# Decoder layer: multi-level gated attention, cross-attention, mixture-of-experts feed-forward

A Trainium2 kernel in raw Bass, and a series of changes to it. Each change is traced through the code, then its result is given.

The kernel runs over groups of four sequences and, inside each group, over heads numbered `n = i * H + h`. For each head PE projects into PSUM banks, ACT and Pool move and scale the results into buffers doubled by head parity, and PE forms seven levels of key-query products while DVE decays `qk_dec` between levels. DVE masks the products in `bank_lo` and `bank_hi` and sums them into `blocks`, which ACT expands into `attnT` for the product with the values. Cross-attention and the expert layers of one group are interleaved with the heads of the next, and part of the last group's share runs in two halves. Semaphores that only count upward order the engines, with most wait values computed from the head or group index.

## The inputs

The reference program's inputs, by name, type and shape:

~~~text
x: float32 [16, 128, 256]
ctx_1024: float32 [16, 128, 256]
L0_attn_Wq: float32 [256, 1024]
L0_attn_Wk: float32 [256, 1024]
L0_attn_Wv: float32 [256, 1024]
L0_attn_Wg: float32 [256, 1024]
L0_attn_Wo: float32 [1024, 256]
L0_xattn_W: float32 [256, 256]
L0_ffn_gate_w: float32 [8, 256]
L0_ffn_down_w: float32 [8, 64, 256]
L0_ffn_down_b: float32 [8, 64]
L0_ffn_up_w: float32 [8, 256, 64]
L0_ffn_up_b: float32 [8, 256]
~~~

## The kernel

This version passes the check below. Parts that the changes do not touch are left out, as marked.

~~~python
from contextlib import ExitStack
import numpy as np
import concourse.bass as bass
from concourse import mybir
P = 128
F32 = mybir.dt.float32
F32R = mybir.dt.float32r
U32 = mybir.dt.uint32
ALU = mybir.AluOpType
ACT = mybir.ActivationFunctionType
AX = mybir.AxisListType.X
LN_EPS = 1e-5
NORM_EPS = 1e-12
TOPW_EPS = 1e-8
LEVELS = 7
BLOCK = 32
OUTER = LEVELS - 1
INNER = 5
def shape_constants(sequences):
    ident = np.eye(P, dtype=np.float32)
    s = np.arange(P)[:, None] % BLOCK
    t = np.arange(BLOCK)[None, :]
    owned = [s == t] + [((s >> (l + 1)) == (t >> (l + 1))) & ((s >> l) % 2 == 0) & ((t >> l) % 2 == 1)
                        for l in range(INNER)]
    owned = np.stack([np.tile(m, (1, sequences)) for m in owned], axis=1).astype(np.float32)
    experts = np.broadcast_to(np.arange(8, dtype=np.float32), (P, 8)).copy()
    return ident, owned, experts
def decoder_kernel(nc, x, ctx, ctxT, wq, wk, wv, wg, wo, xwT, gateT, downT, down_b, up, up_b,
                   ident_c, owned_c, experts_c, out):
    B, T, D = x.shape
    H = wq.shape[1] // P
    KC = D // P
    GB = 4
    NG = B // GB
    N = GB * T
    E = gateT.shape[1]
    EJ = downT.shape[1] // P
    assert T == P and D == 256 and N == 512 and E == 8
    with ExitStack() as stack:
        def sb(name, shape, dt=F32):
            return stack.enter_context(nc.sbuf_tensor(name, shape, dt))
        def bank(name):
            return stack.enter_context(nc.psum_tensor(name, [P, 512], F32))
        def sem(name):
            return stack.enter_context(nc.semaphore(name))
        HI, LO = 0, 1
# ... lines 47 to 56 left out
        N_IN = GB * BLOCK
# ... lines 58 to 68 left out
        mean_var = sb("mean_var", [P, GB, 2])
        var_eps = sb("var_eps", [P, GB])
        rstd = sb("rstd", [P, GB])
        xn = sb("xn", [P, GB, D])
        xnT = sb("xnT", [P, 2, KC, N], F32R)
        alpha = sb("alpha", [P, 2, N])
        q_raw = sb("q_raw", [P, 2, N])
        qk_dec = sb("qk_dec", [P, 2, 2, N])
        self_diag = sb("self_diag", [P, 2 * GB, BLOCK])
        spans = sb("spans", [P, N])
        self_sq = sb("self_sq", [P, 2 * GB])
        norm_sq = sb("norm_sq", [P, 2, GB])
        rnorm = sb("rnorm", [P, 2, 2, GB])
        v_raw = sb("v_raw", [P, 2, GB, 2, P])
        v_sb = sb("v_sb", [P, 2, GB, P])
        by_level = sb("by_level", [P, 1 + INNER, GB, BLOCK])
        blocks = sb("blocks", [P, GB, BLOCK])
        attnT = sb("attnT", [P, GB, T])
        o_sb = sb("o_sb", [P, GB, P])
        oT_sb = sb("oT_sb", [P, H, N])
        x_mid = sb("x_mid", [P, GB, D])
        projT = sb("projT", [P, KC, GB, T])
        row_max = sb("row_max", [P, GB])
        neg_max = sb("neg_max", [P, GB])
        prob_sum = sb("prob_sum", [P, GB])
        prob_rsum = sb("prob_rsum", [P, GB])
        pooled = sb("pooled", [P, KC, GB])
        gated = sb("gated", [P, KC, GB, E])
        logits = sb("logits", [P, GB, E])
        gate_max = sb("gate_max", [P, GB])
        gate_exp = sb("gate_exp", [P, GB, E])
        gate_sum = sb("gate_sum", [P, GB])
        top_val = sb("top_val", [P, GB, 8])
        top_idx = sb("top_idx", [P, GB, 8], U32)
        top_num = sb("top_num", [P, GB, 8])
        is_first = sb("is_first", [P, GB, E])
# ... lines 105 to 120 left out
        DOWN = 4
# ... lines 122 to 150 left out
        def fills(i, f):
            if isinstance(i, int) and i == 0:
                return 0 if f <= XT1 else 1
            left_out = 0
            if isinstance(i, int) and i == NG:
                left_out = 7 if f == UPB else 6
            return 11 * i - 9 + f // 2 - left_out
        def norms_done(i, k):
            if isinstance(i, int) and i == 0:
                return 0
            return 3 * i - 2 + k
        (MM_WO, MM_X2T, MM_SCORES, MM_PT, MM_AV, MM_X3T) = range(1, 7)
        (TO_X2T, TO_PROBS, TO_PT, TO_X3T) = range(1, 5)
        (AT_MID, AT_STATS, AT_MEAN, AT_VAR, AT_XN, AT_MAX, AT_NEG_MAX, AT_RSUM,
         AT_MID2, AT_STATS2, AT_MEAN2, AT_VAR2, AT_XN2, AT_POOLED, AT_X3T) = range(1, 16)
        half_bank = ((bank_k, bank_q), (bank_lo, bank_hi))
        def positive(engine, s, value):
            if not isinstance(value, int) or value > 0:
                engine.wait_ge(s, value)
        def view(tensor, start, dims):
            whole = tensor[:]
            return bass.AP(whole.tensor, whole.offset + start, [list(whole.ap[0])] + dims)
        SMALL = 11
        N_W, N_C = 16 * 6, 16 * 2
        block = stack.enter_context(nc.Block())
        @block.sync
        def _(sp):
            def load_x(i):
                sp.dma_start(x_next[:], x[bass.ts(i, GB)].rearrange("b t d -> t b d")).then_inc(x_in, 16)
            def load_ctxT(i):
                for c in range(KC):
                    sp.dma_start(ctxT_sb[:, c], ctxT[bass.ts(i, GB), P * c:P * c + P].rearrange("b p t -> p b t")
                                 ).then_inc(ctxT_in, 16)
            def load_ctx(i):
                sp.dma_start(ctx_sb[:], ctx[bass.ts(i, GB)].rearrange("b t d -> t b d")).then_inc(ctx_in, 16)
            load_x(0)
            sp.dma_start(ident[:], ident_c).then_inc(ident_in, 16)
            for dst, src, s in ((stage_g, wg, wg_in), (stage_q, wq, wq_in), (stage_k, wk, wk_in),
                                (stage_v, wv, wv_in)):
                sp.dma_start(dst.rearrange("p (c n) -> p c n", c=KC),
                             src.rearrange("(c p) n -> p c n", p=P)).then_inc(s, 16)
            for dst, src in ((owned, owned_c), (experts, experts_c)):
                sp.dma_start(dst[:], src).then_inc(c_in, 16)
            load_ctxT(0)
# ... lines 195 to 206 left out
            def store(i):
                ended = isinstance(i, int) and i == NG
                for f in (UPB, UPA if ended else KEY1):
                    sp.wait_ge(tail_free[f % 2], fills(i, f) + 1)
                sp.dma_start(out[bass.ts(i - 1, GB)].rearrange("b t d -> t b d"), out_sb[:]).then_inc(out_free, 16)
            def body(i, last):
                sp.wait_ge(tail_mm[1], fills(i, XT1))
                load_ctxT(i)
                if not last:
                    sp.wait_ge(x_res_set, i + 1)
                    sp.wait_ge(ln_out, norms_done(i, 0) + 1)
                    load_x(i + 1)
                sp.wait_ge(tail_mm[1], fills(i, AV1) + 1)
                load_ctx(i)
                store(i)
            with sp.Fori(1, NG - 1) as i:
                body(i, False)
            body(NG - 1, True)
            store(NG)
            sp.wait_ge(out_free, 16 * (NG + 1))
        @block.gpsimd
        def _(pool):
            nc.gpsimd.memset(neg_half[:], -0.5)
            nc.gpsimd.memset(ones[:], 1.0)
            nc.gpsimd.memset(out_sb[:], 0.0).then_inc(out_free, 16)
            nc.gpsimd.memset(attnT[:], 0.0).then_inc(consts_set, 1)
            pool.wait_ge(consts_set, 1)
            def ln_power(i, k):
                pool.wait_ge(ln_var, norms_done(i, k) + 1)
                positive(pool, ln_out, norms_done(i, k))
                nc.gpsimd.tensor_tensor(rstd[:], var_eps[:], neg_half[:, 0:GB], ALU.pow).then_inc(ln_rstd, 1)
            def keep_x(i):
                pool.wait_ge(x_in, 16 * (i + 1))
                if not (isinstance(i, int) and i == 0):
                    for f in (WO0, WO1):
                        pool.wait_ge(tail_free[f % 2], fills(i, f) + 1)
                nc.gpsimd.tensor_tensor(pool_scratch[:], neg_half[:, 0:1], neg_half[:, 0:1], ALU.mult)
                nc.gpsimd.tensor_copy(x_res[:], x_next[:]).then_inc(x_res_set, 1)
            def reciprocal_norms(n, par):
                pool.wait_ge(norm_sq_set, n + 1)
                if not (isinstance(n, int) and n < 2):
                    pool.wait_ge(v_set, n - 1)
                    pool.wait_ge(o_set, n - 1)
                nc.gpsimd.tensor_tensor(rnorm[:, par].rearrange("p a b -> p (a b)"),
                                        norm_sq[:].rearrange("p a b -> p (a b)"), neg_half[:],
                                        ALU.pow).then_inc(rnorm_set, 1)
            def q_decayed(n, par):
                pool.wait_ge(q_set, n + 1)
                pool.wait_ge(alpha_set, n + 1)
                if not (isinstance(n, int) and n < 2):
                    pool.wait_ge(level_mm, LEVELS * (n - 1))
                nc.gpsimd.tensor_tensor(qk_dec[:, par, 0], q_raw[:, par], alpha[:, par], ALU.mult).then_inc(level0_set, 1)
            def v_scaled(i, h):
                n, par = i * H + h, h % 2
# ... lines 261 to 264 left out
                nc.gpsimd.tensor_tensor(v_sb[:, par], v_raw[:, h // 2 % 2, :, par],
                                        rnorm[:, par, 1].unsqueeze(2).broadcast_to([P, GB, P]),
                                        ALU.mult).then_inc(v_set, 1)
            def weigh(i, j):
                pool.wait_ge(tail_free[(H0 + j) % 2], fills(i, H0 + j) + 1)
                pool.wait_ge(small, SMALL * i)
                hj = hidden[:, j].rearrange("p (b t) -> p b t", b=GB)
                nc.gpsimd.tensor_tensor(hj, hj, weight_col[:, j].unsqueeze(2).broadcast_to([P, GB, T]),
                                        ALU.mult).then_inc(weighted, 1)
            def body(i, tail, last=False):
                q_decayed(i * H, 0)
# ... lines 276 to 298 left out
            for z, step in ((0, 1), (1, 1), (0, 2), (1, 2)):
                pool.wait_ge(half_row[z], AT_VAR if step == 1 else AT_VAR2)
                nc.gpsimd.tensor_tensor(rstd[:, 2 * z:2 * z + 2], var_eps[:, 2 * z:2 * z + 2], neg_half[:, 0:2],
                                        ALU.pow).then_inc(half_rstd[z], 1)
# ... lines 303 to 305 left out
        def _(act):
            def head_in(n, par, hook):
                hook("first")
                act.wait_ge(g_mm, n + 1)
                if not (isinstance(n, int) and n < 2):
                    act.wait_ge(level_mm, LEVELS * (n - 1))
                nc.scalar.activation(alpha[:, par], bank_gv[:], ACT.Sigmoid).then_inc(alpha_set, 1)
                hook("alpha")
                act.wait_ge(q_mm, n + 1)
                nc.scalar.copy(q_raw[:, par], bank_q[:]).then_inc(q_set, 1)
                hook("q")
                act.wait_ge(k_mm, n + 1)
                nc.scalar.copy(qk_dec[:, par, 1], bank_k[:]).then_inc(k_set, 1)
                hook("k")
            def v_out(i, m):
                pair, half = m // 2, m % 2
                act.wait_ge(v_mm, i * H + m + 1)
                positive(act, v_set, i * H + 2 * pair - 2)
                nc.scalar.copy(v_raw[:, pair % 2, 2 * half:2 * half + 2],
                               bank_gv[:].rearrange("p (b h v) -> p b h v", b=2, h=2)).then_inc(v_raw_set, 1)
            def oT_out(n, h):
                act.wait_ge(oT_mm, n + 1)
                nc.scalar.copy(oT_sb[:, h], bank_o[:]).then_inc(oT_set, 1)
            def expand(n):
                positive(act, o_mm, n)
                act.wait_ge(level_mm, LEVELS * (n + 1))
                near = bank_q[:, 0:GB * BLOCK].rearrange("p (b t) -> p b t", b=GB)
                far = bank_q[:, GB * BLOCK:3 * GB * BLOCK].rearrange("p (b t) -> p b t", b=GB)
                for lo in (0, 2 * BLOCK):
                    nc.scalar.copy(attnT[lo:lo + BLOCK, :, lo + BLOCK:lo + 2 * BLOCK], near[lo:lo + BLOCK])
                nc.scalar.copy(attnT[0:T // 2, :, T // 2:T], far[0:T // 2])
                act.wait_ge(blocks_set, n + 1)
                for r in range(T // BLOCK):
                    lo = BLOCK * r
                    last = nc.scalar.copy(attnT[lo:lo + BLOCK, :, lo:lo + BLOCK], blocks[lo:lo + BLOCK])
                last.then_inc(attnT_set, 1)
            def tail_to(dst, i, f):
                act.wait_ge(tail_mm[f % 2], fills(i, f) + 1)
                nc.scalar.copy(dst, tails[f % 2][:]).then_inc(tail_free[f % 2], 1)
            def gelu(i, f):
                j = f - H0
                act.wait_ge(tail_mm[f % 2], fills(i, f) + 1)
                nc.scalar.activation(hidden[:, j], tails[f % 2][:], ACT.Gelu,
                                     bias=downb_sb[:, j:j + 1]).then_inc(tail_free[f % 2], 1)
            def keys_out(i, f):
                tail_to(projT[:, f % 2].rearrange("p b t -> p (b t)"), i, f)
            def tail_part(i, s, place):
                at = (s, place)
                if at == (1, "alpha"):
                    tail_to(x2T[:, 0], i, X2T0)
                    tail_to(x2T[:, 1], i, X2T1)
                if at == (2, "first"):
                    act.wait_ge(max_set, i)
                    for b in range(GB):
                        last = nc.scalar.activation(probs[:, b], tail0[:, T * b:T * b + T], ACT.Exp,
                                                    bias=neg_max[:, b:b + 1], accum_out=prob_sum[:, b:b + 1])
                    last.then_inc(tail_free[0], 1)
                if at == (2, "q"):
                    tail_to(probsT[:].rearrange("p b t -> p (b t)"), i, PT)
                if at == (4, "alpha"):
                    for c in range(KC):
                        act.wait_ge(tail_mm[c], fills(i, X3T0 + c) + 1)
                        nc.scalar.copy(x3T[:, HI, c], tails[c][:]).then_inc(x3T_hi, 1)
                if at == (5, "k"):
                    act.wait_ge(logits_set, i)
                    nc.scalar.activation(gate_exp[:], logits[:], ACT.Exp).then_inc(gate_exp_set, 1)
                    gelu(i, H0)
                if at == (5, "last"):
                    gelu(i, H1)
                    gelu(i, H2)
                if at == (6, "first"):
                    gelu(i, H3)
                if at == (6, "last") and not (isinstance(i, int) and i == NG):
                    keys_out(i, KEY0)
            def split_weights(k):
                act.wait_ge((wg_in, wq_in, wk_in, wv_in, down_in)[k], 16)
                parts, whole = staged[k]
                nc.scalar.copy(parts[:, HI].rearrange("p c n -> p (c n)"), whole).then_inc(w_hi, 1)
            def xnT_upper(i):
                if not (isinstance(i, int) and i == 0):
                    act.wait_ge(v_mm, i * H)
                for c in range(KC):
                    act.wait_ge(tail_mm[c], fills(i, XT0 + c) + 1)
                    nc.scalar.copy(xnT[:, HI, c], tails[c][:]).then_inc(xT_hi, 1)
            def body(i, tail, last=False):
                head_in(i * H, 0, lambda place: None)
# ... lines 392 to 395 left out
                for h in range(H):
                    n = i * H + h
                    def hook(place):
                        if tail:
                            tail_part(i, h, place)
                    if h < H - 1:
                        head_in(n + 1, (h + 1) % 2, hook)
                    if h + 2 < H:
                        v_out(i, h + 2)
                    if not tail and h == H - 2:
                        split_weights(DOWN)
                    if h == H - 1:
                        if not tail:
                            keys_out(i, KEY0)
                        keys_out(i, KEY1)
                        if not last:
                            xnT_upper(i + 1)
                    expand(n)
                    if h > 0:
                        oT_out(n - 1, h - 1)
                    hook("last")
            act.wait_ge(consts_set, 1)
            split_weights(0)
            xnT_upper(0)
            for k in range(1, 4):
                split_weights(k)
            body(0, False)
            act.wait_ge(w_in, N_W)
            with act.Fori(1, NG - 1) as i:
                body(i, True)
            body(NG - 1, True, last=True)
            oT_out(NG * H - 1, H - 1)
            def half_rows(z, step):
                act.wait_ge(half_mm[z], MM_X2T if step == TO_X2T else MM_X3T)
                dst = x2T if step == TO_X2T else x3T[:, HI]
                nc.scalar.copy(dst[:, :, 2 * T * z:2 * T * z + 2 * T],
                               half_bank[z][1][:].rearrange("p (c n) -> p c n", c=KC)).then_inc(half_out[z], 1)
            def half_probs(z):
                act.wait_ge(half_row[z], AT_NEG_MAX)
                for m in range(2):
                    b = 2 * z + m
                    last = nc.scalar.activation(probs[:, b], half_bank[z][0][:, T * m:T * m + T], ACT.Exp,
                                                bias=neg_max[:, b:b + 1], accum_out=prob_sum[:, b:b + 1])
                last.then_inc(half_out[z], 1)
            def half_probsT(z):
                act.wait_ge(half_mm[z], MM_PT)
                nc.scalar.copy(probsT[:, 2 * z:2 * z + 2],
                               half_bank[z][1][:, 0:2 * T].rearrange("p (b t) -> p b t", b=2)).then_inc(half_out[z], 1)
# ... lines 444 to 455 left out
        def _(dve):
            def wait_first(s, value):
                dve.wait_ge(s, value)
                nc.vector.memset(scratch[:], 0.0)
            def ln_stats(i, k, src, half=None):
                for b in range(GB) if half is None else (2 * half, 2 * half + 1):
                    last = nc.vector.bn_stats(stats[:, b], src[:, b])
                if half != 0:
                    last.then_inc(ln_stat, 1)
            def ln_variance(i, k):
# ... lines 466 to 470 left out
                dve.wait_ge(ln_stat, 2 * base + 2)
                nc.vector.tensor_scalar(var_eps[:], mean_var[:, :, 1], LN_EPS, None, ALU.add).then_inc(ln_var, 1)
            def ln_normalize(i, k, src):
                dve.wait_ge(ln_rstd, norms_done(i, k) + 1)
                if k > 0:
                    f = (None, XT1, X2T1)[k]
                    if not (isinstance(i, int) and i == NG and k == 1):
                        dve.wait_ge(tail_mm[1], fills(i, f) + 1)
                for b in range(GB):
                    last = nc.vector.tensor_scalar(xn[:, b], src[:, b], mean_var[:, b, 0:1], rstd[:, b:b + 1],
                                                   ALU.subtract, ALU.mult)
                last.then_inc(ln_out, 1)
            def decay(n, par, l):
                w = 2 ** (l - 1)
                m = N // (2 * w)
                src = spans if l > 1 else alpha
                off = (0 if l > 1 else par * N) + (0 if l < 3 else 2 * (N // 2 - N // 2 ** (l - 1)))
                pair = view(qk_dec, par * 2 * N + w, [[N - w, 2], [2 * w, m], [1, w]])
                other = view(src, off, [[1, 2], [2, m], [0, w]])
                dve.wait_ge(level_mm, LEVELS * n + l)
                dve.wait_ge(k_set, n + 1) if l == 1 else dve.wait_ge(span_set, 5 * n + l - 1)
                dve.wait_ge(level0_set, n + 1) if l == 1 else dve.wait_ge(decayed, OUTER * n + l - 1)
                nc.vector.tensor_tensor(pair, pair, other, ALU.mult).then_inc(decayed, 1)
                if l < LEVELS - 1:
                    to = 2 * (N // 2 - N // 2 ** l)
                    nc.vector.tensor_tensor(spans[:, to:to + m], view(src, off, [[2, m]]),
                                            view(src, off + 1, [[2, m]]), ALU.mult).then_inc(span_set, 1)
            def mask(n, half):
                slots = slice(0, 4) if half == 0 else slice(4, 6)
                of_bank = (bank_lo, bank_hi)[half][:, 0:(4 if half == 0 else 2) * N_IN]
                dve.wait_ge(level_mm, LEVELS * n + (3 if half == 0 else 5))
                nc.vector.tensor_tensor(by_level[:, slots].rearrange("p l b t -> p l (b t)"),
                                        of_bank.rearrange("p (l m) -> p l m", m=N_IN),
                                        owned[:, slots], ALU.mult).then_inc(masked, 1)
                if half == 1:
                    dve.wait_ge(masked, 2 * n + 2)
                    positive(dve, attnT_set, n)
                    nc.vector.tensor_reduce(blocks[:].rearrange("p b t -> p (b t)"),
                                            by_level[:].rearrange("p l b t -> p (b t) l"), AX,
                                            ALU.add).then_inc(blocks_set, 1)
            def squares_in(n):
                dve.wait_ge(norm_mm, n + 1)
                positive(dve, rnorm_set, n)
                nc.vector.tensor_tensor(self_diag[:].rearrange("p (a b) t -> p a (b t)", a=2),
                                        bank_k[:, 0:2 * N_IN].rearrange("p (a m) -> p a m", a=2),
                                        owned[:, 0:1].broadcast_to([P, 2, N_IN]), ALU.mult).then_inc(self_set, 1)
                dve.wait_ge(self_set, 2 * n + 1)
                nc.vector.tensor_reduce(self_sq[:], self_diag[:], AX, ALU.add).then_inc(self_set, 1)
                dve.wait_ge(self_set, 2 * n + 2)
                nc.vector.tensor_scalar(norm_sq[:].rearrange("p a b -> p (a b)"), self_sq[:],
                                        NORM_EPS * NORM_EPS, None, ALU.max).then_inc(norm_sq_set, 1)
            def o_scaled(n, par):
                dve.wait_ge(o_mm, n + 1)
                positive(dve, oT_mm, n)
                nc.vector.tensor_tensor(o_sb[:], bank_o[:].rearrange("p (b v) -> p b v", b=GB),
                                        rnorm[:, par, 0].unsqueeze(2).broadcast_to([P, GB, P]),
                                        ALU.mult).then_inc(o_set, 1)
            def softmaxed_gate(i, part):
                count = [SMALL * (i - 1) + (0, 5, 9)[part]]
                def link(ins, plain=False):
                    ins.then_inc(small, 1)
                    count[0] = count[0] + 1
                    (wait_first if plain else dve.wait_ge)(small, count[0])
                def wide(a):
                    return a.unsqueeze(2).broadcast_to([P, GB, E])
                if part == 0:
                    dve.wait_ge(gate_exp_set, i)
# ... lines 538 to 563 left out
            def residual(i):
                dve.wait_ge(x_res_set, i)
                for f in (WO0, WO1):
                    k = f - WO0
                    dve.wait_ge(tail_mm[k], fills(i, f) + 1)
                    nc.vector.tensor_tensor(x_mid[:, 2 * k:2 * k + 2],
                                            tails[k][:].rearrange("p (b d) -> p b d", b=2),
                                            x_res[:, 2 * k:2 * k + 2], ALU.add).then_inc(tail_free[k], 1)
            def cross_residual(i, f):
                dve.wait_ge(tail_mm[f % 2], fills(i, f) + 1)
# ... lines 574 to 579 left out
            def last_residual(i, f):
                dve.wait_ge(out_free, 16 * i)
                k = f - UPA
                dve.wait_ge(tail_mm[f % 2], fills(i, f) + 1)
                nc.vector.tensor_tensor(out_sb[:, 2 * k:2 * k + 2],
                                        tails[f % 2][:].rearrange("p (b d) -> p b d", b=2),
                                        x_mid[:, 2 * k:2 * k + 2], ALU.add).then_inc(tail_free[f % 2], 1)
            def gate_products():
                nc.vector.tensor_tensor(gated[:], pooled[:].unsqueeze(3).broadcast_to([P, KC, GB, E]),
                                        gate_sb[:].unsqueeze(2).broadcast_to([P, KC, GB, E]),
                                        ALU.mult).then_inc(gated_set, 1)
            def weigh(i, j):
                dve.wait_ge(tail_free[(H0 + j) % 2], fills(i, H0 + j) + 1)
                dve.wait_ge(small, SMALL * i)
                hj = hidden[:, j].rearrange("p (b t) -> p b t", b=GB)
                nc.vector.tensor_tensor(hj, hj, weight_col[:, j].unsqueeze(2).broadcast_to([P, GB, T]),
                                        ALU.mult).then_inc(weighted, 1)
            def tail_part(i, s, slot):
                at = (s, slot)
                if at == (0, 1):
# ... lines 600 to 607 left out
                if at == (1, 6):
# ... lines 609 to 611 left out
                    dve.wait_ge(row_stat, 2 * (i - 1) + 1)
                    nc.vector.tensor_scalar(neg_max[:], row_max[:], -1.0, None, ALU.mult).then_inc(max_set, 1)
                if at == (2, 3):
                    dve.wait_ge(tail_free[0], fills(i, SCORES) + 1)
# ... lines 616 to 630 left out
                if s == 4 and slot in (3, 5):
                    c = (slot - 3) // 2
                    dve.wait_ge(x3T_hi, KC * (i - 1) + c + 1)
                    nc.vector.tensor_reduce(pooled[:, c],
                                            tails[c][:].rearrange("p (b t) -> p b t", b=GB), AX,
                                            ALU.add).then_inc(pooled_set, 1)
                if s == 4 and slot in (4, 6):
                    c = (slot - 4) // 2
# ... lines 639 to 643 left out
                if at == (5, 2):
                    dve.wait_ge(tail_mm[0], fills(i, GATE) + 1)
                    nc.vector.tensor_scalar(logits[:].rearrange("p b e -> p (b e)"), tail0[:, 0:GB * E], 1.0 / T, None,
                                            ALU.mult).then_inc(tail_free[0], 1)
                    dve.wait_ge(tail_free[0], fills(i, GATE) + 1)
                    nc.vector.tensor_reduce(gate_max[:], logits[:], AX, ALU.max).then_inc(gate_max_set, 1)
                    dve.wait_ge(gate_max_set, i)
                    nc.vector.tensor_tensor(logits[:], logits[:], gate_max[:].unsqueeze(2).broadcast_to([P, GB, E]),
# ... lines 652 to 664 left out
            def split_weights(k):
                dve.wait_ge(w_hi, k + 1)
                parts, whole = staged[k]
                upper = parts[:, HI].bitcast(F32).rearrange("p c n -> p (c n)")
                nc.vector.tensor_tensor(parts[:, LO].rearrange("p c n -> p (c n)"), whole, upper,
                                        ALU.subtract).then_inc(w_split, 1)
            def xnT_lower(i):
                for c in range(KC):
                    dve.wait_ge(xT_hi, KC * i + c + 1)
                    nc.vector.tensor_tensor(xnT[:, LO, c], tails[c][:], xnT[:, HI, c].bitcast(F32),
                                            ALU.subtract).then_inc(tail_free[c], 1)
            def next_x(i, slot):
                if slot == 1:
                    dve.wait_ge(x_in, 16 * (i + 1))
                if slot in (1, 2):
                    ln_stats(i, 0, x_next, slot - 1)
                if slot == 3:
                    ln_variance(i, 0)
                if slot == 4:
                    ln_normalize(i, 0, x_next)
            def body(i, tail, last=False):
                if tail:
                    o_scaled(i * H - 1, (H - 1) % 2)
                squares_in(i * H)
                if tail:
                    residual(i)
                for h in range(H):
                    n, par, more = i * H + h, h % 2, h < H - 1
                    if tail:
                        tail_part(i, h, 0)
                    for l in range(1, LEVELS):
                        decay(n, par, l)
                        if l == 3:
                            mask(n, 0)
                        if l == 5 and h > 0:
                            o_scaled(n - 1, 1 - par)
                        if l == 6 and not tail and h == H - 2:
                            split_weights(DOWN)
                        if l == 6 and not more and not last:
                            xnT_lower(i + 1)
                        if l == 6:
                            mask(n, 1)
                        if l == 6 and more:
                            squares_in(n + 1)
                        if tail:
                            tail_part(i, h, l)
                        if not more and not last:
                            next_x(i + 1, l)
            for slot in range(1, 5):
                next_x(0, slot)
            split_weights(0)
            xnT_lower(0)
            for k in range(1, 4):
                split_weights(k)
            dve.wait_ge(c_in, N_C)
            body(0, False)
            dve.wait_ge(w_in, N_W)
# ... lines 722 to 725 left out
            def done(ins, z):
                ins.then_inc(half_row[z], 1)
            def half_mid(z, step):
                dve.wait_ge(half_mm[z], MM_WO if step == AT_MID else MM_AV)
                two = slice(2 * z, 2 * z + 2)
                if step == AT_MID:
                    dve.wait_ge(x_res_set, NG)
# ... lines 733 to 752 left out
            def half_xn(z, count):
                dve.wait_ge(half_rstd[z], count)
                for b in (2 * z, 2 * z + 1):
                    ins = nc.vector.tensor_scalar(xn[:, b], x_mid[:, b], mean_var[:, b, 0:1], rstd[:, b:b + 1],
                                                  ALU.subtract, ALU.mult)
                done(ins, z)
            def half_max(z):
                two = slice(2 * z, 2 * z + 2)
                dve.wait_ge(half_mm[z], MM_SCORES)
                scores = half_bank[z][0][:, 0:2 * T].rearrange("p (b t) -> p b t", b=2)
                done(nc.vector.tensor_reduce(row_max[:, two], scores, AX, ALU.max), z)
                dve.wait_ge(half_row[z], AT_MAX)
                done(nc.vector.tensor_scalar(neg_max[:, two], row_max[:, two], -1.0, None, ALU.mult), z)
            def half_rsum(z):
                two = slice(2 * z, 2 * z + 2)
                dve.wait_ge(half_out[z], TO_PROBS)
                done(nc.vector.reciprocal(prob_rsum[:, two], prob_sum[:, two]), z)
# ... lines 770 to 801 left out
        def _(pe):
            mm = nc.tensor.matmul
            PARTS = ((HI, HI), (HI, LO), (LO, HI))
            def project(w, dst, h):
                for c in range(KC):
                    for k, (a, b) in enumerate(PARTS):
                        last = mm(dst[:], w[:, a, c, P * h:P * h + P], xnT[:, b, c], start=(c == 0 and k == 0),
                                  stop=(c == KC - 1 and k == 2))
                return last
            def project_g(i, h):
                n = i * H + h
                positive(pe, v_raw_set, n + (1 if h > 0 else 0))
                project(wg_sb, bank_gv, h).then_inc(g_mm, 1)
            def project_q(n, h):
                positive(pe, attnT_set, n - (1 if h > 0 else 0))
                project(wq_sb, bank_q, h).then_inc(q_mm, 1)
            def project_k(n, h):
                positive(pe, norm_sq_set, n)
                project(wk_sb, bank_k, h).then_inc(k_mm, 1)
# ... lines 821 to 834 left out
            def norms(n, par):
                pe.wait_ge(q_set, n + 1)
                pe.wait_ge(k_set, n + 1)
                block_products(bank_k, 0, q_raw[:, par], q_raw[:, par])
                block_products(bank_k, 1, qk_dec[:, par, 1], qk_dec[:, par, 1]).then_inc(norm_mm, 1)
            def block_products(dst, slot, left, right):
                for b in range(GB):
                    for r in range(T // BLOCK):
                        at = T * b + BLOCK * r
                        to = slot * GB * BLOCK + b * BLOCK
                        last = mm(dst[BLOCK * r:BLOCK * r + BLOCK, to:to + BLOCK], left[:, at:at + BLOCK],
                                  right[:, at:at + BLOCK], start=True, stop=True)
                return last
            def level(n, par, l, more):
                q, k = qk_dec[:, par, 0], qk_dec[:, par, 1]
                if l > 0:
                    pe.wait_ge(decayed, OUTER * n + l)
                if l == 0:
                    pe.wait_ge(level0_set, n + 1)
                    pe.wait_ge(k_set, n + 1)
                    pe.wait_ge(q_set, n + 1)
                    positive(pe, masked, 2 * n)
                    block_products(bank_lo, 0, k, q_raw[:, par])
                    last = block_products(bank_lo, 1, k, q)
                elif l < 3:
                    last = block_products(bank_lo, l + 1, k, q)
                elif l < INNER:
                    last = block_products(bank_hi, l - 3, k, q)
                else:
                    if l == INNER:
                        pe.wait_ge(q_set, n + (2 if more else 1))
                    w = 2 ** l
                    for b in range(GB):
                        for s in range(0, T, 2 * w):
                            at, to = T * b + s, (0 if l == INNER else GB * BLOCK) + w * b
                            last = mm(bank_q[s:s + w, to:to + w], k[:, at:at + w], q[:, at + w:at + 2 * w],
                                      start=True, stop=True)
                last.then_inc(level_mm, 1)
            def attend(n, par):
                positive(pe, oT_set, n)
                pe.wait_ge(attnT_set, n + 1)
                pe.wait_ge(v_set, n + 1)
                for b in range(GB):
                    last = mm(bank_o[:, P * b:P * b + P], attnT[:, b], v_sb[:, par, b], start=True, stop=True)
                last.then_inc(o_mm, 1)
            def attend_transposed(n):
                pe.wait_ge(o_set, n + 1)
                for b in range(GB):
                    last = nc.tensor.transpose(bank_o[:, P * b:P * b + P], o_sb[:, b], ident[:])
                last.then_inc(oT_mm, 1)
            def fill(i, f):
                positive(pe, tail_free[f % 2], fills(i, f))
                return tails[f % 2]
            def transposed(i, f0):
                for c in range(KC):
                    dst = fill(i, f0 + c)
                    for b in range(GB):
                        last = nc.tensor.transpose(dst[:, T * b:T * b + T], xn[:, b, P * c:P * c + P], ident[:])
                    last.then_inc(tail_mm[(f0 + c) % 2], 1)
# ... lines 894 to 932 left out
            def tail_part(i, s, l):
                at = (s, l)
                if at == (1, 1) or at == (4, 1):
                    pe.wait_ge(ln_out, norms_done(i, 1 if s == 1 else 2) + 1)
                    transposed(i, X2T0 if s == 1 else X3T0)
                if at == (1, 3):
                    pe.wait_ge(tail_free[0], fills(i, X2T0) + 1)
                    pe.wait_ge(tail_free[1], fills(i, X2T1) + 1)
                    dst = fill(i, SCORES)
                    for b in range(GB):
                        for c in range(KC):
                            last = mm(dst[:, T * b:T * b + T], x2T[:, c, T * b:T * b + T], projT[:, c, b],
                                      start=(c == 0), stop=(c == KC - 1))
                    last.then_inc(tail_mm[0], 1)
                if at == (2, 2):
                    pe.wait_ge(tail_free[0], fills(i, SCORES) + 1)
                    dst = fill(i, PT)
                    for b in range(GB):
                        last = nc.tensor.transpose(dst[:, T * b:T * b + T], probs[:, b], ident[:])
                    last.then_inc(tail_mm[1], 1)
                if at == (2, 4):
                    pe.wait_ge(tail_free[1], fills(i, PT) + 1)
                    pe.wait_ge(ctx_in, 16 * i)
                    for f in (AV0, AV1):
                        dst = fill(i, f)
                        for m in range(2):
                            b = 2 * (f - AV0) + m
                            last = mm(dst[:, D * m:D * m + D], probsT[:, b], ctx_sb[:, b], start=True, stop=True)
                        last.then_inc(tail_mm[f % 2], 1)
                if at == (5, 1):
                    if not (isinstance(i, int) and i == NG):
                        pe.wait_ge(tail_free[0], fills(i, X3T0) + 1)
                    hidden_units(i, H0)
                if at == (5, 1):
                    pe.wait_ge(gated_set, i)
                    dst = fill(i, GATE)
                    for c in range(KC):
                        last = mm(dst[:, 0:GB * E], ones[:].broadcast_to([P, P]),
                                  gated[:, c].rearrange("p b e -> p (b e)"), start=(c == 0), stop=(c == KC - 1))
                    last.then_inc(tail_mm[0], 1)
                if at == (5, 6):
                    for f in (H1, H2, H3):
                        hidden_units(i, f)
                if at == (6, 5) and not (isinstance(i, int) and i == NG):
                    cross_keys(i, KEY0)
                if at == (6, 6):
                    pe.wait_ge(small, SMALL * i)
                    dst = fill(i, WT)
                    for b in range(GB):
                        last = nc.tensor.transpose(dst[0:E, T * b:T * b + T], weight[:, b], ident[:])
                    last.then_inc(tail_mm[1], 1)
            def normalized(i):
                pe.wait_ge(ln_out, norms_done(i, 0) + 1)
                transposed(i, XT0)
# ... lines 987 to 1047 left out
            def half_wo(b, heads):
                z, m = b // 2, b % 2
                for h in heads:
                    ins = mm(half_bank[z][0][:, D * m:D * m + D], oT_sb[:, h, T * b:T * b + T], wo_sb[:, h],
                             start=(h == 0), stop=(h == H - 1))
                if m == 1 and heads[-1] == H - 1:
                    ins.then_inc(half_mm[z], 1)
            def half_transposed(z, step):
                pe.wait_ge(half_row[z], AT_XN if step == MM_X2T else AT_XN2)
                for c in range(KC):
                    for m in range(2):
# ... lines 1059 to 1070 left out
            def half_probsT(z):
                pe.wait_ge(half_out[z], TO_PROBS)
                for m in range(2):
                    last = nc.tensor.transpose(half_bank[z][1][:, T * m:T * m + T], probs[:, 2 * z + m], ident[:])
                last.then_inc(half_mm[z], 1)
            def half_context(z):
                pe.wait_ge(half_out[z], TO_PT)
                for m in range(2):
                    b = 2 * z + m
                    last = mm(half_bank[z][0][:, D * m:D * m + D], probsT[:, b], ctx_sb[:, b], start=True, stop=True)
                last.then_inc(half_mm[z], 1)
# ... lines 1082 to 1115 left out
def kernel(x, ctx_1024, L0_attn_Wq, L0_attn_Wk, L0_attn_Wv, L0_attn_Wg, L0_attn_Wo, L0_xattn_W,
# ... lines 1117 to 1119 left out
    E, BN, D = L0_ffn_down_w.shape
# ... lines 1121 to 1136 left out
    args = [nc.dram_tensor(name, a.shape, mybir.dt.from_np(a.dtype), kind="ExternalInput").ap()
            for name, a in arrays.items()]
    out = nc.dram_tensor("out_dram", x.shape, F32, kind="ExternalOutput").ap()
# ... lines 1140 to 1143 left out
~~~

## The check

Each version is built for the chip and then run in the instruction-level simulator with its race detector on. The run must end, and the outputs must be finite and agree with the reference within bounds. A version can fail by a data race (a PSUM bank conflict among them), a semaphore race, a deadlock, NaN or inf, wrong values, a read of memory that it has not written, or a refusal by the build. The simulator fills memory that was never written with NaN and refuses most reads of bytes that still belong to an earlier tile.

## Change 1, to the kernel above

~~~diff
--- before.py
+++ after.py
@@ -853,7 +853,8 @@
                     pe.wait_ge(level0_set, n + 1)
                     pe.wait_ge(k_set, n + 1)
                     pe.wait_ge(q_set, n + 1)
-                    positive(pe, masked, 2 * n)
+                    positive(pe, masked, n)
+                    positive(pe, blocks_set, n)
                     block_products(bank_lo, 0, k, q_raw[:, par])
                     last = block_products(bank_lo, 1, k, q)
                 elif l < 3:
~~~

In `level` at `l == 0`, the wait on `masked` drops from `2 * n` to `n`, and a wait for `blocks_set` to reach `n` is added. Two things are to be checked: whether `blocks_set` at `n` means both `mask` reads of head `n - 1` have finished before `bank_lo` is rewritten, and whether the later writes of `bank_hi` stay ordered behind the read of it by `mask`.

`mask` increments `masked` twice per head. Its half-1 call then runs `dve.wait_ge(masked, 2 * n + 2)` before the `tensor_reduce` that increments `blocks_set` once. Take `level` for n = 3: the third `blocks_set` increment is head 2's reduction, which started only when `masked` stood at 6, two from each of heads 0, 1 and 2. `positive(pe, blocks_set, n)` therefore covers both mask reads, and the looser `positive(pe, masked, n)` lets nothing through early.

PE writes `bank_hi` at levels 3 and 4. Level 3 waits for `decayed` at 6n + 3, and that `decay` waited for `level_mm` at 7n + 3, so level 0 of head n had already passed its wait. The `bank_hi` read of head n - 1 is among the 2n increments of `masked` that `blocks_set` at n covers.

The reduction of head n - 1 also needs `attnT_set` at n - 1. Level 0 waits for `q_set` at n + 1, which follows `project_q`, and `project_q` itself waits for `attnT_set` at n - 1 or n. The new wait closes no circle.

Verdict: it passes the check.

Result: the version passed the check.

## Change 2, on top of change 1

~~~diff
--- before.py
+++ after.py
@@ -81,8 +81,7 @@
         rnorm = sb("rnorm", [P, 2, 2, GB])
         v_raw = sb("v_raw", [P, 2, GB, 2, P])
         v_sb = sb("v_sb", [P, 2, GB, P])
-        by_level = sb("by_level", [P, 1 + INNER, GB, BLOCK])
-        blocks = sb("blocks", [P, GB, BLOCK])
+        blocks = sb("blocks", [P, 2, GB, BLOCK])
         attnT = sb("attnT", [P, GB, T])
         o_sb = sb("o_sb", [P, GB, P])
         oT_sb = sb("oT_sb", [P, H, N])
@@ -229,6 +228,7 @@
             nc.gpsimd.memset(neg_half[:], -0.5)
             nc.gpsimd.memset(ones[:], 1.0)
             nc.gpsimd.memset(out_sb[:], 0.0).then_inc(out_free, 16)
+            nc.gpsimd.memset(blocks[:], 0.0)
             nc.gpsimd.memset(attnT[:], 0.0).then_inc(consts_set, 1)
             pool.wait_ge(consts_set, 1)
             def ln_power(i, k):
@@ -326,7 +326,7 @@
             def oT_out(n, h):
                 act.wait_ge(oT_mm, n + 1)
                 nc.scalar.copy(oT_sb[:, h], bank_o[:]).then_inc(oT_set, 1)
-            def expand(n):
+            def expand(n, par):
                 positive(act, o_mm, n)
                 act.wait_ge(level_mm, LEVELS * (n + 1))
                 near = bank_q[:, 0:GB * BLOCK].rearrange("p (b t) -> p b t", b=GB)
@@ -337,7 +337,7 @@
                 act.wait_ge(blocks_set, n + 1)
                 for r in range(T // BLOCK):
                     lo = BLOCK * r
-                    last = nc.scalar.copy(attnT[lo:lo + BLOCK, :, lo:lo + BLOCK], blocks[lo:lo + BLOCK])
+                    last = nc.scalar.copy(attnT[lo:lo + BLOCK, :, lo:lo + BLOCK], blocks[lo:lo + BLOCK, par])
                 last.then_inc(attnT_set, 1)
             def tail_to(dst, i, f):
                 act.wait_ge(tail_mm[f % 2], fills(i, f) + 1)
@@ -410,7 +410,7 @@
                         keys_out(i, KEY1)
                         if not last:
                             xnT_upper(i + 1)
-                    expand(n)
+                    expand(n, h % 2)
                     if h > 0:
                         oT_out(n - 1, h - 1)
                     hook("last")
@@ -495,19 +495,19 @@
                     to = 2 * (N // 2 - N // 2 ** l)
                     nc.vector.tensor_tensor(spans[:, to:to + m], view(src, off, [[2, m]]),
                                             view(src, off + 1, [[2, m]]), ALU.mult).then_inc(span_set, 1)
-            def mask(n, half):
-                slots = slice(0, 4) if half == 0 else slice(4, 6)
-                of_bank = (bank_lo, bank_hi)[half][:, 0:(4 if half == 0 else 2) * N_IN]
+            def mask(n, par, half):
+                slots = range(0, 4) if half == 0 else range(4, 6)
                 dve.wait_ge(level_mm, LEVELS * n + (3 if half == 0 else 5))
-                nc.vector.tensor_tensor(by_level[:, slots].rearrange("p l b t -> p l (b t)"),
-                                        of_bank.rearrange("p (l m) -> p l m", m=N_IN),
-                                        owned[:, slots], ALU.mult).then_inc(masked, 1)
+                if half == 0 and not (isinstance(n, int) and n < 2):
+                    dve.wait_ge(attnT_set, n - 1)
+                for slot in slots:
+                    of_bank = (bank_lo, bank_hi)[half][:, N_IN * (slot - slots[0]):N_IN * (slot - slots[0]) + N_IN]
+                    last = nc.vector.copy_predicated(blocks[:, par].rearrange("p b t -> p (b t)"),
+                                                     owned[:, slot].bitcast(U32), of_bank)
+                    if slot == 3:
+                        last.then_inc(masked, 1)
                 if half == 1:
-                    dve.wait_ge(masked, 2 * n + 2)
-                    positive(dve, attnT_set, n)
-                    nc.vector.tensor_reduce(blocks[:].rearrange("p b t -> p (b t)"),
-                                            by_level[:].rearrange("p l b t -> p (b t) l"), AX,
-                                            ALU.add).then_inc(blocks_set, 1)
+                    last.then_inc(blocks_set, 1)
             def squares_in(n):
                 dve.wait_ge(norm_mm, n + 1)
                 positive(dve, rnorm_set, n)
@@ -695,7 +695,7 @@
                     for l in range(1, LEVELS):
                         decay(n, par, l)
                         if l == 3:
-                            mask(n, 0)
+                            mask(n, par, 0)
                         if l == 5 and h > 0:
                             o_scaled(n - 1, 1 - par)
                         if l == 6 and not tail and h == H - 2:
@@ -703,7 +703,7 @@
                         if l == 6 and not more and not last:
                             xnT_lower(i + 1)
                         if l == 6:
-                            mask(n, 1)
+                            mask(n, par, 1)
                         if l == 6 and more:
                             squares_in(n + 1)
                         if tail:
~~~

`mask` now writes a two-slot `blocks`, zeroed once, through one `copy_predicated` per slot, replacing `by_level` and the reduction. Two things are to be checked: whether every `copy_predicated` into `blocks[:, par]` is ordered behind the preceding one that writes the same bytes, and whether the wait on `attnT_set` puts the first write behind the reads by `expand` of head `n - 2`.

For head 0, `mask(n, par, 0)` issues four `copy_predicated` instructions, slots 0 to 3. Each names `blocks[:, par]` as output, the same 128 columns on all 128 partitions. `dve.wait_ge(level_mm, LEVELS * n + 3)` stands once, before the loop, and concerns PE. No wait stands inside the loop, and slot 0 carries no increment; only slot 3 increments `masked`.

Slot 1 thus writes `blocks` with nothing showing that slot 0's write has finished. Queue order does not supply it: the Trainium skill, "VectorE: DVE Perf Modes", says the drain between Vector ops is no data-visibility fence. The masks select disjoint elements, yet both output operands name the same bytes. Slot 5 after slot 4 in half 1 has the same gap, but slot 1 is issued earlier.

`expand` increments `attnT_set` once per head, on its last copy. The wait for n - 1 covers heads 0 to n - 2 and precedes slot 0 when n is 2 or more, so that place holds. The unordered writes inside one head are a data race.

Verdict: it fails with a data race.

Result: the version failed with a data race.

~~~text
RaceCondition: Single-core race (core 0)
WRITE(blocks) without proper synchronization with prior op WRITE(blocks) which is DVE instruction #30, but this WRITE is only synchronized with DVE instructions through #27.
Prior Instruction I-1334 : DVE CopyPredicated wait:S[level_mm]>=3 out=[dt.float32@blocks_set:[[256, 128], [1, 128]]] in=[dt.uint32@owned_set:[[768, 128], [1, 128]], dt.float32@bank_lo_set:[[512, 128], [1, 128]]] 
Current Instruction I-1335 : DVE CopyPredicated out=[dt.float32@blocks_set:[[256, 128], [1, 128]]] in=[dt.uint32@owned_set+128:[[768, 128], [1, 128]], dt.float32@bank_lo_set+128:[[512, 128], [1, 128]]] 
~~~

## Change 3, to the kernel above

This one passes the check and is taken as given; later changes start from it.

~~~diff
--- before.py
+++ after.py
@@ -164,6 +164,8 @@
         (AT_MID, AT_STATS, AT_MEAN, AT_VAR, AT_XN, AT_MAX, AT_NEG_MAX, AT_RSUM,
          AT_MID2, AT_STATS2, AT_MEAN2, AT_VAR2, AT_XN2, AT_POOLED, AT_X3T) = range(1, 16)
         half_bank = ((bank_k, bank_q), (bank_lo, bank_hi))
+        def level_slot(l):
+            return (bank_lo, 1 + l // 2) if l % 2 == 0 else (bank_hi, l // 2)
         def positive(engine, s, value):
             if not isinstance(value, int) or value > 0:
                 engine.wait_ge(s, value)
~~~

## Change 4, on top of change 3

~~~diff
--- before.py
+++ after.py
@@ -81,8 +81,7 @@
         rnorm = sb("rnorm", [P, 2, 2, GB])
         v_raw = sb("v_raw", [P, 2, GB, 2, P])
         v_sb = sb("v_sb", [P, 2, GB, P])
-        by_level = sb("by_level", [P, 1 + INNER, GB, BLOCK])
-        blocks = sb("blocks", [P, GB, BLOCK])
+        blocks = sb("blocks", [P, 2, GB, BLOCK])
         attnT = sb("attnT", [P, GB, T])
         o_sb = sb("o_sb", [P, GB, P])
         oT_sb = sb("oT_sb", [P, H, N])
@@ -231,6 +230,7 @@
             nc.gpsimd.memset(neg_half[:], -0.5)
             nc.gpsimd.memset(ones[:], 1.0)
             nc.gpsimd.memset(out_sb[:], 0.0).then_inc(out_free, 16)
+            nc.gpsimd.memset(blocks[:], 0.0)
             nc.gpsimd.memset(attnT[:], 0.0).then_inc(consts_set, 1)
             pool.wait_ge(consts_set, 1)
             def ln_power(i, k):
@@ -328,7 +328,7 @@
             def oT_out(n, h):
                 act.wait_ge(oT_mm, n + 1)
                 nc.scalar.copy(oT_sb[:, h], bank_o[:]).then_inc(oT_set, 1)
-            def expand(n):
+            def expand(n, par):
                 positive(act, o_mm, n)
                 act.wait_ge(level_mm, LEVELS * (n + 1))
                 near = bank_q[:, 0:GB * BLOCK].rearrange("p (b t) -> p b t", b=GB)
@@ -339,7 +339,7 @@
                 act.wait_ge(blocks_set, n + 1)
                 for r in range(T // BLOCK):
                     lo = BLOCK * r
-                    last = nc.scalar.copy(attnT[lo:lo + BLOCK, :, lo:lo + BLOCK], blocks[lo:lo + BLOCK])
+                    last = nc.scalar.copy(attnT[lo:lo + BLOCK, :, lo:lo + BLOCK], blocks[lo:lo + BLOCK, par])
                 last.then_inc(attnT_set, 1)
             def tail_to(dst, i, f):
                 act.wait_ge(tail_mm[f % 2], fills(i, f) + 1)
@@ -412,7 +412,7 @@
                         keys_out(i, KEY1)
                         if not last:
                             xnT_upper(i + 1)
-                    expand(n)
+                    expand(n, h % 2)
                     if h > 0:
                         oT_out(n - 1, h - 1)
                     hook("last")
@@ -491,25 +491,23 @@
                 other = view(src, off, [[1, 2], [2, m], [0, w]])
                 dve.wait_ge(level_mm, LEVELS * n + l)
                 dve.wait_ge(k_set, n + 1) if l == 1 else dve.wait_ge(span_set, 5 * n + l - 1)
+                if l == 1 and not (isinstance(n, int) and n < 2):
+                    dve.wait_ge(attnT_set, n - 1)
+                if l > 1:
+                    dve.wait_ge(masked, INNER * n + l - 1)
                 dve.wait_ge(level0_set, n + 1) if l == 1 else dve.wait_ge(decayed, OUTER * n + l - 1)
                 nc.vector.tensor_tensor(pair, pair, other, ALU.mult).then_inc(decayed, 1)
                 if l < LEVELS - 1:
                     to = 2 * (N // 2 - N // 2 ** l)
                     nc.vector.tensor_tensor(spans[:, to:to + m], view(src, off, [[2, m]]),
                                             view(src, off + 1, [[2, m]]), ALU.mult).then_inc(span_set, 1)
-            def mask(n, half):
-                slots = slice(0, 4) if half == 0 else slice(4, 6)
-                of_bank = (bank_lo, bank_hi)[half][:, 0:(4 if half == 0 else 2) * N_IN]
-                dve.wait_ge(level_mm, LEVELS * n + (3 if half == 0 else 5))
-                nc.vector.tensor_tensor(by_level[:, slots].rearrange("p l b t -> p l (b t)"),
-                                        of_bank.rearrange("p (l m) -> p l m", m=N_IN),
-                                        owned[:, slots], ALU.mult).then_inc(masked, 1)
-                if half == 1:
-                    dve.wait_ge(masked, 2 * n + 2)
-                    positive(dve, attnT_set, n)
-                    nc.vector.tensor_reduce(blocks[:].rearrange("p b t -> p (b t)"),
-                                            by_level[:].rearrange("p l b t -> p (b t) l"), AX,
-                                            ALU.add).then_inc(blocks_set, 1)
+            def keep_owned(n, par, l):
+                slot = l % OUTER
+                bank_of, at = level_slot(l - 1) if l < OUTER else (bank_lo, 0)
+                of_bank = bank_of[:, N_IN * at:N_IN * at + N_IN]
+                nc.vector.copy_predicated(blocks[:, par].rearrange("p b t -> p (b t)"),
+                                          owned[:, slot].bitcast(U32),
+                                          of_bank).then_inc(masked if l < OUTER else blocks_set, 1)
             def squares_in(n):
                 dve.wait_ge(norm_mm, n + 1)
                 positive(dve, rnorm_set, n)
@@ -696,16 +694,13 @@
                         tail_part(i, h, 0)
                     for l in range(1, LEVELS):
                         decay(n, par, l)
-                        if l == 3:
-                            mask(n, 0)
+                        keep_owned(n, par, l)
                         if l == 5 and h > 0:
                             o_scaled(n - 1, 1 - par)
                         if l == 6 and not tail and h == H - 2:
                             split_weights(DOWN)
                         if l == 6 and not more and not last:
                             xnT_lower(i + 1)
-                        if l == 6:
-                            mask(n, 1)
                         if l == 6 and more:
                             squares_in(n + 1)
                         if tail:
@@ -855,13 +850,12 @@
                     pe.wait_ge(level0_set, n + 1)
                     pe.wait_ge(k_set, n + 1)
                     pe.wait_ge(q_set, n + 1)
-                    positive(pe, masked, 2 * n)
+                    positive(pe, masked, INNER * n)
+                    positive(pe, blocks_set, n)
                     block_products(bank_lo, 0, k, q_raw[:, par])
-                    last = block_products(bank_lo, 1, k, q)
-                elif l < 3:
-                    last = block_products(bank_lo, l + 1, k, q)
+                    last = block_products(*level_slot(0), k, q)
                 elif l < INNER:
-                    last = block_products(bank_hi, l - 3, k, q)
+                    last = block_products(*level_slot(l), k, q)
                 else:
                     if l == INNER:
                         pe.wait_ge(q_set, n + (2 if more else 1))
~~~

Levels alternate between `bank_lo` and `bank_hi`, and `keep_owned` copies one slot per level into a two-slot `blocks`, replacing `mask` and `by_level`. Two things are to be checked: whether the `masked`, `decayed` and `blocks_set` counts keep `level` from writing a bank that `keep_owned` is reading, and whether each write of `blocks[:, par]` follows the preceding write and the last read by `expand`.

`level_slot` puts levels 0, 2, 4 in `bank_lo` slots 1 to 3 and levels 1, 3 in `bank_hi`. For l from 2 to 4, level l waits for `decayed` at 6n + l, and that `decay` waited for `masked` at 5n + l - 1: `keep_owned` at l - 1 has finished reading level l - 2, the bank's previous user. `keep_owned` at l below 6 reads level l - 1, in the other bank, and at 6 it reads slot 0 of `bank_lo`. Its steps 5 and 6 read `bank_lo` while levels 5 and 6 write `bank_q`; head n + 1 enters at `masked` 5(n + 1) and `blocks_set` n + 1, all six reads.

Step 1 follows `attnT_set` at n - 1, so `expand` of head n - 2 has read the slot. Steps 2 to 6 follow the `masked` wait in their `decay`. Heads 0 and 1 follow `level0_set`, issued by Pool behind `consts_set`; by the Trainium skill, "GPSIMD Engine Reference", each core finishes its share of the zeroing before `attnT`'s.

The `masked` waits name earlier DVE work, and `project_q` already waited for `attnT_set` at n - 1, so no circle forms.

Verdict: it passes the check.

Result: the version passed the check.
